# A change to a kernel

A Trainium2 kernel in raw Bass. Each change is traced through the code before it is run; then its result is given, and at the end why.

## The inputs

From the reference program:

~~~python
kernel_name = 'mk_vit_tower_d1_tok_img512_r4_a38f97'
~~~

The reference program's inputs, by name, type and shape:

~~~text
x: float32 [128, 64, 64, 3]
L0_tok_conv_w: float32 [16, 16, 15, 128]
L0_tok_conv_b: float32 [128]
L0_tok_gamma: float32 [128]
L0_tok_beta: float32 [128]
L0_tok_dense_w: float32 [128, 128]
L0_tok_dense_b: float32 [128]
L0_attn_wq: float32 [128, 128]
L0_attn_bq: float32 [128]
L0_attn_wk: float32 [128, 128]
L0_attn_bk: float32 [128]
L0_attn_wv: float32 [128, 128]
L0_attn_bv: float32 [128]
L0_attn_wg: float32 [128, 128]
L0_attn_bg: float32 [128]
L0_ffn_gate_w: float32 [64, 128]
L0_ffn_w1: float32 [64, 128, 64]
L0_ffn_w3: float32 [64, 128, 64]
L0_ffn_w2: float32 [64, 64, 128]
L0_ffn_sw1: float32 [128, 128]
L0_ffn_sw3: float32 [128, 128]
L0_ffn_sw2: float32 [128, 128]
~~~

## The kernel

This version passes the check below. Parts that the changes do not touch are left out, as marked.

~~~python
from contextlib import ExitStack
import numpy as np
import concourse.bass as bass
from concourse import mybir
F32 = mybir.dt.float32
BF16 = mybir.dt.bfloat16
I32 = mybir.dt.int32
U32 = mybir.dt.uint32
ALU = mybir.AluOpType
ACT = mybir.ActivationFunctionType
AX = mybir.AxisListType
P = 128
IMAGES, SIDE, CH = 128, 64, 3
PATCH = 16
GRID = SIDE // PATCH
T = GRID * GRID
TOKENS = IMAGES * T
NT = TOKENS // P
TG = 4
NG = NT // TG
GN = TG * P
TS = 2
NS = NT // TS
LATE = 5
GB = IMAGES // NG
KP = PATCH * PATCH * CH
NCH = KP // P
EDGE = PATCH * CH
HEADS = 8
HD = P // HEADS
QM = 4
NE = 64
TOPK = 2
CAP = 256
HID = 64
BLK = 128
EG = 4
NEG = NE // EG
NOV = 32
BIG = 1 << 20
LN_TOK, LN = 1e-3, 1e-5
ROUTE_SCALE = 2.5
ROWS = NE * CAP + NOV * BLK
assert (TOKENS * TOPK) // (BLK + 1) < NOV
def constants():
    ident = np.eye(P, dtype=np.float32)
    center = ident - np.float32(1.0 / P)
    gam = (1.0 - 2.0 ** (-5.0 - np.arange(HEADS, dtype=np.float32))).astype(np.float32)
    j, i = np.arange(P)[:, None], np.arange(P)[None, :]
    keep = (j // T == i // T) & (j >= i)
    decay = np.zeros((P, HEADS, P), np.float32)
# ... lines 52 to 54 left out
    before = (j < i).astype(np.float32)
# ... lines 56 to 60 left out
NC_CONST = 3 * P + 2 * NE + QM + HEADS * P
def tower(nc, xp, xe, wp, we, sq, w13, w2, vecs, rows, cst, out):
    ctx = ExitStack()
    with ctx:
        def sb(name, shape, dt=F32):
            return ctx.enter_context(nc.sbuf_tensor(name, shape, dt))
        def sem(name):
            return ctx.enter_context(nc.semaphore(name))
        buf = nc.dram_tensor("expert_rows", (ROWS, P), F32, kind="Internal").ap()
        C = sb("C", [P, NC_CONST])
# ... lines 71 to 75 left out
        head = C[:, 3 * P + 2 * NE:3 * P + 2 * NE + QM]
        decay = C[:, 3 * P + 2 * NE + QM:NC_CONST]
        V = sb("V", [P, 5])
        conv_b, gamma, beta, bq, bk = (V[:, n:n + 1] for n in range(5))
        R = sb("R", [P, 3 * P])
        vg_bias, dense_bias = R[:, 0:2 * P], R[:, 2 * P:3 * P]
        SQ = sb("SQ", [P, 8 * P + NE])
        dw, wq, wk, wvg, s1, s3, s2, gw = (SQ[:, a:b] for a, b in (
            (0, P), (P, 2 * P), (2 * P, 3 * P), (3 * P, 5 * P), (5 * P, 6 * P), (6 * P, 7 * P),
            (7 * P, 8 * P), (8 * P, 8 * P + NE)))
        WP = sb("WP", [P, 2, 5, NCH // 2, P])
        W = sb("W", [P, NCH, P])
        WE = sb("WE", [2 * EDGE, 2, P])
        gdw = sb("gdw", [P, P])
        WD = sb("WD", [P, P])
        betab = sb("betab", [P, P])
        cvec = sb("cvec", [P, P])
        bqm = sb("bqm", [P, QM])
        before = sb("before", [P, P], BF16)
        ones = sb("ones", [P, P], BF16)
        mhalf = sb("mhalf", [P, 1])
        FILLR = 16
        fill = sb("fill", [P, FILLR, P])
        XR = 8
        X = sb("X", [P, 2, NCH, GN])
        XE = sb("XE", [2 * EDGE, 2, 2, GN])
# ... lines 102 to 110 left out
        qm = sb("qm", [P, 2, QM, P])
        kT = sb("kT", [P, 2, 2, P])
        vg = sb("vg", [P, 4, 2 * P])
        ST = sb("ST", [P, 2, HEADS, P])
# ... lines 115 to 122 left out
        OH = sb("OH", [P, 4, TOPK, NE], BF16)
# ... lines 124 to 131 left out
        NW = 6
        NY = 4
# ... lines 134 to 138 left out
        hT = sb("hT", [P, 2, EG, BLK])
        ys = sb("ys", [P, NY, EG, P])
        shg = sb("shg", [P, TS * P])
        shT = sb("shT", [P, TS, P])
        ovv = sb("ovv", [P, NE])
        ovw = sb("ovw", [P, NE])
        ovl = sb("ovl", [P, NOV])
        ovf = sb("ovf", [P, NOV])
        ovrow = sb("ovrow", [P, NOV], I32)
        ovexp = sb("ovexp", [P, NOV], I32)
        ovm = sb("ovm", [P, NOV])
        ova = sb("ova", [P, NOV])
        ovc = sb("ovc", [P, 8])
        ovs = sb("ovs", [P, 1])
        ovn = sb("ovn", [P, 1], I32)
        pr = X[:, :, :, :].rearrange("p a c n -> p (a c n)")[:, 0:NT * TOPK * P].rearrange(
            "p (t k d) -> p t k d", t=NT, k=TOPK)
        bank = [ctx.enter_context(nc.psum_tensor(f"bank{n}", [P, 512], F32)) for n in range(8)]
        CONV, A, TR, QK, VG, S0, S1, O = bank
        XT = A, S1
        GU = bank[2:4]
        Y = bank[4:6]
        SH1, SH3 = CONV[:, 0:TS * P], CONV[:, TS * P:2 * TS * P]
        c_in, v_in, r_in, sq_in, we_in = sem("c_in"), sem("v_in"), sem("r_in"), sem("sq_in"), sem("we_in")
        wp_in = [sem("wp_in0"), sem("wp_in1")]
        x_in = [[sem(f"x_in{n}_{part}") for part in range(3)] for n in range(2)]
        filled_tile, filled, pr_zeroed = sem("filled_tile"), sem("filled"), sem("pr_zeroed")
        spare_filled = sem("spare_filled")
        ones_set, kT_zeroed = sem("ones_set"), sem("kT_zeroed")
        w_ready, wd_in_ready, wd_ps, wd_ready, cvec_ready, bqm_ready, before_ready = (sem(n) for n in (
            "w_ready", "wd_in_ready", "wd_ps", "wd_ready", "cvec_ready", "bqm_ready", "before_ready"))
        conv_ps, yT_ready = sem("conv_ps"), sem("yT_ready")
        y_ps, ystat, r1_ready, h_ready, hstat, r2_ready = (sem(n) for n in (
            "y_ps", "ystat", "r1_ready", "h_ready", "hstat", "r2_ready"))
        xn_ready, xnT_ps, xnT_ready = sem("xn_ready"), sem("xnT_ps"), sem("xnT_ready")
        qk_ps, vg_ps, qk_ready, vg_ready, g_ready = (sem(n) for n in (
            "qk_ps", "vg_ps", "qk_ready", "vg_ready", "g_ready"))
        s_ps, st_ready, av_ps, av_read, h2stat, r3_ready, h2_ready = (sem(n) for n in (
            "s_ps", "st_ready", "av_ps", "av_read", "h2stat", "r3_ready", "h2_ready"))
        xf_ready, x2T_ps, x2T_ready, lg_ps, th_ready, oh_ready = (sem(n) for n in (
            "xf_ready", "x2T_ps", "x2T_ready", "lg_ps", "th_ready", "oh_ready"))
        acc_ready, pos_ps, pos_read, slot_ready = (sem(n) for n in (
            "acc_ready", "pos_ps", "pos_read", "slot_ready"))
        sent = [sem(f"sent{n}") for n in range(XR)]
        dve_step, pool_step = sem("dve_step"), sem("pool_step")
        count_ps, list_ready = sem("count_ps"), sem("list_ready")
        xb_in = [sem(f"xb_in{n}") for n in range(NW + 1)]
        ew_in = [sem(f"ew_in{n}") for n in range(NW + 1)]
        xbT_ps, xbT_ready, gu_ps, gs_ready, hT_ready, ey_ps, ys_ready = (sem(n) for n in (
            "xbT_ps", "xbT_ready", "gu_ps", "gs_ready", "hT_ready", "ey_ps", "ys_ready"))
        put = [sem(f"put{n}") for n in range(NY)]
        sh_ps, shg_ready, shT_ready, so_ps, so_ready = (sem(n) for n in (
            "sh_ps", "shg_ready", "shT_ready", "so_ps", "so_ready"))
        pr_in = [sem(f"pr_in{n}") for n in range(NS)]
        fin_ready, stored = sem("fin_ready"), sem("stored")
        block = ctx.enter_context(nc.Block())
        NB = NEG + 1
        OVER = NEG - NY
        def group(i):
            return i if i < OVER else i - 1
        def loaded(i):
            return (NW, EG) if i == OVER else (group(i) % NW, group(i) // NW + 1)
        def run_before(g):
            return g + 1 if g < OVER else g + 2
        def stores(i):
            return sum(EG if j == OVER else 1 for j in range(i % NY, min(i, NB), NY))
        MORE = NOV // EG - 1
        LAST = NT + 5
        SHARED = [TG * (NG - 1) - 1 + p for p in range(LATE)]
        assert all(i >= TS * p + TS + 3 for p, i in enumerate(SHARED)) and SHARED[-1] + 1 < LAST
        FILLS = NE * CAP // P // FILLR
        SPARES = NOV * BLK // P // FILLR
        assert FILLS * FILLR * P == NE * CAP and SPARES * FILLR * P == NOV * BLK
        def first_blocks(g):
            return buf[g * EG * CAP:(g + 1) * EG * CAP].rearrange("(e s) w -> s e w", e=EG)[0:BLK]
        @block.sync
        def _(sp):
            HC = NCH // 2
            def load_group(g):
                if g >= 2:
                    sp.wait_ge(conv_ps, g - 1)
                for n in range(2):
                    if g == 0:
                        sp.dma_start(WP[:, n], wp[n]).then_inc(wp_in[n], 16)
                    sp.dma_start(X[:, g % 2, n * HC:(n + 1) * HC], xp[g, :, n * HC:(n + 1) * HC]
                                 ).then_inc(x_in[g % 2][n], 16)
                sp.dma_start(XE[:, g % 2], xe[g]).then_inc(x_in[g % 2][2], 16)
            load_group(0)
            sp.dma_start(WE[:, :, :], we.rearrange("(c k) d -> k c d", k=2 * EDGE)).then_inc(we_in, 16)
            sp.dma_start(V[:, :], vecs).then_inc(v_in, 16)
            sp.dma_start(SQ[:, :], sq).then_inc(sq_in, 16)
            sp.dma_start(C[:, :], cst).then_inc(c_in, 16)
            sp.dma_start(R[:, :], rows.partition_broadcast(P)).then_inc(r_in, 16)
            load_group(1)
            sp.wait_ge(filled_tile, 1)
            main = buf[0:NE * CAP].rearrange("(p r) w -> p r w", p=P)
            spare = buf[NE * CAP:].rearrange("(p r) w -> p r w", p=P)
            for n in range(FILLS):
                if n == 3:
                    load_group(2)
                sp.dma_start(main[:, n * FILLR:(n + 1) * FILLR], fill[:, :, :]).then_inc(filled, 16)
            load_group(3)
            for n in range(SPARES):
                sp.dma_start(spare[:, n * FILLR:(n + 1) * FILLR], fill[:, :, :]).then_inc(spare_filled, 16)
            def load_weights(g):
                if g >= NW:
                    sp.wait_ge(ey_ps, run_before(g - NW))
                sp.dma_start(w13s[:, g % NW], w13[g * EG:(g + 1) * EG].rearrange("e d n -> d e n")
                             ).then_inc(ew_in[g % NW], 16)
                sp.dma_start(w2s[HID:P, g % NW], w2[g * EG:(g + 1) * EG].rearrange("e d n -> d e n")
                             ).then_inc(ew_in[g % NW], 16)
            def load_rows(g):
                if g >= NW:
                    sp.wait_ge(xbT_ps, run_before(g - NW))
                sp.dma_start(xb[:, g % NW], first_blocks(g)).then_inc(xb_in[g % NW], 16)
            def load_overflow(n, e):
                row = sp.value_load(ovrow[0:1, bass.ds(n * EG + e, 1)], min_val=0,
                                    max_val=NE * CAP + (NOV - 1) * BLK)
                sp.dma_start(xb[:, NW, e], buf[bass.ds(row, BLK), :]).then_inc(xb_in[NW], 16)
                exp = sp.value_load(ovexp[0:1, bass.ds(n * EG + e, 1)], min_val=0, max_val=NE - 1)
                sp.dma_start(w13s[:, NW, e],
                             w13[bass.ds(exp, 1)].rearrange("e d n -> (e d) n")).then_inc(ew_in[NW], 16)
                sp.dma_start(w2s[HID:P, NW, e],
                             w2[bass.ds(exp, 1)].rearrange("e d n -> (e d) n")).then_inc(ew_in[NW], 16)
            for q in range(NW):
                load_weights(q)
            for n in range(XR):
                sp.wait_ge(sent[n], 16 * TOPK * (NT // XR))
            for q in range(NW):
                load_rows(q)
            sp.wait_ge(list_ready, 1)
            sp.wait_ge(spare_filled, 16 * SPARES)
            for g in range(NW, NEG):
                if (g - NW) % 2 == 0 and (g - NW) // 2 < EG:
                    load_overflow(0, (g - NW) // 2)
                load_weights(g)
                load_rows(g)
            more = sp.value_load(ovn[0:1, 0:1], min_val=0, max_val=NOV // EG - 1)
            for n in range(MORE):
                with sp.If(more > n):
                    sp.wait_ge(ey_ps, NB + n)
                    for e in range(EG):
                        load_overflow(n + 1, e)
            ov = out.rearrange("(t p) d -> p t d", p=P)
            for p in range(NS):
                sp.wait_ge(fin_ready, p + 1)
                sp.dma_start(ov[:, p * TS:(p + 1) * TS], h[:, p * TS:(p + 1) * TS]).then_inc(stored, 16)
            sp.wait_ge(stored, 16 * NS)
        @block.tensor
        def _(pe):
            HC = NCH // 2
            def conv(g, j):
                if j % HC == 0:
                    pe.wait_ge(x_in[g % 2][j // HC], 16 * (g // 2 + 1))
                    if g == 0 and j < NCH:
                        pe.wait_ge(w_ready, j // HC + 1)
                    if g == 0 and j == NCH:
                        pe.wait_ge(we_in, 16)
                if j == 0 and g >= 1:
                    pe.wait_ge(yT_ready, g)
                if j < NCH:
                    w, x = W[:, j], X[:, g % 2, j]
                else:
                    w, x = WE[:, j - NCH], XE[:, g % 2, j - NCH]
                mm = nc.tensor.matmul(CONV[:, :], w, x, start=(j == 0), stop=(j == NCH + 1))
                if j == NCH + 1:
                    mm.then_inc(conv_ps, 1)
            def embed(t):
                pe.wait_ge(yT_ready, t // TG + 1)
                if t >= 1:
                    pe.wait_ge(h_ready, t)
                y = yT[:, t // TG % 2, t % TG * P:(t % TG + 1) * P]
                nc.tensor.transpose(A[:, 0:P], y, ident)
                nc.tensor.matmul(A[:, P:2 * P], y, WD[:, :], start=True, stop=True).then_inc(y_ps, 1)
            def turn_xn(t):
                pe.wait_ge(xn_ready, t + 1)
                if t >= 4:
                    pe.wait_ge(x2T_ready, t - 3)
                nc.tensor.transpose(TR[:, 0:P], xn[:, t % 2], ident).then_inc(xnT_ps, 1)
            def project(t):
                pe.wait_ge(xnT_ready, t + 1)
                if t >= 1:
                    pe.wait_ge(qk_ready, t)
                nc.tensor.matmul(QK[:, 0:P], wq, xnT[:, t % 2], start=True, stop=True)
                nc.tensor.matmul(QK[:, P:2 * P], wk, xnT[:, t % 2], start=True, stop=True).then_inc(qk_ps, 1)
                if t >= 1:
                    pe.wait_ge(vg_ready, t)
                nc.tensor.matmul(VG[:, 0:2 * P], xnT[:, t % 2], wvg, start=True, stop=True).then_inc(vg_ps, 1)
            def scores(t):
                pe.wait_ge(qk_ready, t + 1)
                if t >= 1:
                    pe.wait_ge(st_ready, 2 * t)
                for n, s in enumerate((S0, S1)):
                    mm = nc.tensor.matmul(s[:, :], kT[:, t % 2, n], qm[:, t % 2].rearrange("p a i -> p (a i)"),
                                          start=True, stop=True)
                mm.then_inc(s_ps, 1)
            def attend(t, n):
                if n == 0:
                    pe.wait_ge(vg_ready, t + 1)
                    if t >= 2:
                        pe.wait_ge(th_ready, t - 1)
                pe.wait_ge(st_ready, 2 * t + n + 1)
                for hh in range(n * QM, (n + 1) * QM):
                    mm = nc.tensor.matmul(O[:, hh * HD:(hh + 1) * HD], ST[:, t % 2, hh],
                                          vg[:, t % 4, hh * HD:(hh + 1) * HD], start=True, stop=True)
                if n == 1:
                    mm.then_inc(av_ps, 1)
            def places(t):
                pe.wait_ge(oh_ready, t + 1)
# ... lines 348 to 350 left out
                if t >= 1:
                    pe.wait_ge(acc_ready, t)
                pe.wait_ge(av_read, min(t + 3, NT))
                pe.wait_ge(th_ready, t + 1)
                for k in range(TOPK):
                    mm = nc.tensor.matmul(O[:, 0:NE], before[:, :], OH[:, t % 4, k],
                                          start=(k == 0), stop=(t == 0 and k == TOPK - 1))
                if t >= 1:
                    mm = nc.tensor.matmul(O[:, 0:NE], ones[:, :], acc[:, t % 3], start=False, stop=True)
                mm.then_inc(pos_ps, 1)
            def turn_xf(t):
                pe.wait_ge(xf_ready, t + 1)
                pe.wait_ge(xnT_ready, min(t + 4, NT))
                nc.tensor.transpose(TR[:, 0:P], xrow[:, t % XR], ident).then_inc(x2T_ps, 1)
            def logits(t):
                pe.wait_ge(x2T_ready, t + 1)
                if t >= 1:
                    pe.wait_ge(pos_read, t)
                pe.wait_ge(av_read, min(t + 2, NT))
                nc.tensor.matmul(O[:, 0:NE], x2T[:, t], gw, start=True, stop=True).then_inc(lg_ps, 1)
            def shared_up(p):
                pe.wait_ge(x2T_ready, TS * (p + 1))
                if p == 0:
                    pe.wait_ge(yT_ready, NG)
                else:
                    pe.wait_ge(so_ready, p)
                x = x2T[:, p * TS:(p + 1) * TS].rearrange("p t n -> p (t n)")
                nc.tensor.matmul(SH1, s1, x, start=True, stop=True)
                nc.tensor.matmul(SH3, s3, x, start=True, stop=True).then_inc(sh_ps, 1)
            def shared_down(p):
                pe.wait_ge(shT_ready, p + 1)
                for n in range(TS):
                    mm = nc.tensor.matmul(SH1[:, n * P:(n + 1) * P], shT[:, n], s2, start=True, stop=True)
                mm.then_inc(so_ps, 1)
            for j in range(NCH + 2):
                conv(0, j)
            pe.wait_ge(c_in, 16)
            pe.wait_ge(sq_in, 16)
            pe.wait_ge(wd_in_ready, 1)
            nc.tensor.matmul(QK[:, 0:P], center, gdw[:, :], start=True, stop=True)
            nc.tensor.matmul(VG[:, 0:P], betab[:, :], dw, start=True, stop=True).then_inc(wd_ps, 1)
            pe.wait_ge(wd_ready, 1)
            pe.wait_ge(cvec_ready, 1)
            def conv_step(i, n):
                g, j = (i + 1) // TG + 1, 2 * ((i + 1) % TG) + n
                if i == 0:
                    conv(g, n)
                if g < NG:
                    conv(g, j)
            embed(0)
            for i in range(LAST):
                if 0 <= i - 2 < NT:
                    scores(i - 2)
                if 0 <= i - 4 < NT:
                    turn_xf(i - 4)
                if 0 <= i - 3 < NT:
                    attend(i - 3, 0)
                if i - 1 in SHARED:
                    shared_down(SHARED.index(i - 1))
                if 0 <= i - 1 < NT:
                    project(i - 1)
                if 0 <= i - 3 < NT:
                    attend(i - 3, 1)
                conv_step(i, 0)
                if i in SHARED:
                    shared_up(SHARED.index(i))
# ... lines 417 to 426 left out
            pe.wait_ge(pos_read, NT)
            nc.tensor.matmul(O[:, 0:NE], ones[:, :], acc[:, NT % 3], start=True, stop=True).then_inc(count_ps, 1)
            def turn_rows(q, u, v=0, first=False, back=2):
                if not first:
                    pe.wait_ge(xbT_ready, q - back + 1)
                for e in range(EG):
                    mm = nc.tensor.transpose(XT[u][:, e * BLK:(e + 1) * BLK], xb[:, v, e], ident)
                mm.then_inc(xbT_ps, 1)
            def gate_up(q, u, v=0, first=False, back=2):
                if not first:
                    pe.wait_ge(hT_ready, q - back + 1)
                pe.wait_ge(xbT_ready, q + 1)
                for e in range(EG):
                    mm = nc.tensor.matmul(GU[u][:, e * BLK:(e + 1) * BLK], w13s[:, v, e], xbT[:, u, e],
                                          start=True, stop=True)
                mm.then_inc(gu_ps, 1)
            def down(q, u, v=0, first=False, back=2):
                if not first:
                    pe.wait_ge(ys_ready, q - back + 1)
                pe.wait_ge(hT_ready, q + 1)
                for e in range(EG):
                    mm = nc.tensor.matmul(Y[u][:, e * P:(e + 1) * P], hT[HID:P, u, e], w2s[HID:P, v, e],
                                          start=True, stop=True)
                mm.then_inc(ey_ps, 1)
            for i in range(NB + 2):
                if i < NB:
# ... lines 453 to 474 left out
        def _(act):
            def evac_y(g):
                act.wait_ge(conv_ps, g + 1)
                if g == 0:
                    act.wait_ge(v_in, 16)
                if g >= 2:
                    act.wait_ge(y_ps, TG * (g - 1))
                nc.scalar.activation(yT[:, g % 2].rearrange("d (b p) -> d b p", p=T),
                                     CONV[:, :].rearrange("d (p b) -> d b p", p=T),
                                     ACT.Identity, bias=conv_b).then_inc(yT_ready, 1)
            def evac_xn(t):
                act.wait_ge(xnT_ps, t + 1)
                if t >= 2:
                    act.wait_ge(vg_ps, t - 1)
                nc.scalar.activation(xnT[:, t % 2], TR[:, 0:P], ACT.Copy).then_inc(xnT_ready, 1)
            def evac_qk(t):
# ... lines 491 to 494 left out
                if t >= 2:
                    act.wait_ge(s_ps, t - 1)
                for m in range(QM):
                    nc.scalar.activation(qm[:, t % 2, m], QK[:, 0:P], ACT.Identity,
                                         bias=bqm[:, m:m + 1], scale=head[:, m:m + 1])
                for n in range(2):
                    own = slice(n * P // 2, (n + 1) * P // 2)
                    ins = nc.scalar.activation(kT[own, t % 2, n], QK[own, P:2 * P], ACT.Identity, bias=bk[own])
                ins.then_inc(qk_ready, 1)
            def gates(t):
                act.wait_ge(vg_ready, t + 1)
                nc.scalar.activation(vg[:, t % 4, P:2 * P], vg[:, t % 4, P:2 * P], ACT.Silu).then_inc(g_ready, 1)
            def evac_xf(t):
                act.wait_ge(x2T_ps, t + 1)
                nc.scalar.activation(x2T[:, t], TR[:, 0:P], ACT.Copy).then_inc(x2T_ready, 1)
            def tanhs(t):
                act.wait_ge(lg_ps, t + 1)
                if t >= 2:
                    act.wait_ge(oh_ready, t - 1)
                nc.scalar.activation(th[:, t % 2], O[:, 0:NE], ACT.Tanh, scale=0.5).then_inc(th_ready, 1)
            def shared_gate(p):
                act.wait_ge(sh_ps, p + 1)
                if p >= 1:
                    act.wait_ge(shT_ready, p)
                nc.scalar.activation(shg[:, :], SH1, ACT.Silu).then_inc(shg_ready, 1)
# ... lines 520 to 536 left out
            def evac_rows(q, u, v=0, first=False, back=2):
                act.wait_ge(xbT_ps, q + 1)
                if not first:
                    act.wait_ge(gu_ps, q - back + 1)
                nc.scalar.activation(xbT[:, u].rearrange("p e s -> p (e s)"), XT[u][:, :], ACT.Copy
                                     ).then_inc(xbT_ready, 1)
            def gate(q, u, v=0, first=False, back=2):
                act.wait_ge(gu_ps, q + 1)
                if not first:
                    act.wait_ge(hT_ready, q - back + 1)
                nc.scalar.activation(gs[HID:P, u], GU[u][0:HID, :], ACT.Silu).then_inc(gs_ready, 1)
            for i in range(NB + 1):
                if i < NB:
                    evac_rows(i, i % 2, first=i < 2)
                if 0 <= i - 1 < NB:
                    gate(i - 1, (i - 1) % 2, first=i - 1 < 2)
            for p in range(LATE, NS):
                shared_gate(p)
            more = act.value_load(ovn[0:1, 0:1], min_val=0, max_val=NOV // EG - 1)
            for n in range(MORE):
                with act.If(more > n):
                    evac_rows(n + NB, 0, back=1)
                    gate(n + NB, 0, back=1)
        @block.vector
        def _(dve):
            steps = [0]
            def own(ins):
                steps[0] += 1
                ins.then_inc(dve_step, 1)
                dve.wait_ge(dve_step, steps[0])
            HC = NCH // 2
            for n in range(2):
                dve.wait_ge(wp_in[n], 16)
                c = slice(n * HC, (n + 1) * HC)
                own(nc.vector.tensor_tensor(W[:, c], WP[:, n, 0], WP[:, n, 1], ALU.add))
                for s in range(2, 5):
                    ins = nc.vector.tensor_tensor(W[:, c], W[:, c], WP[:, n, s], ALU.add)
                    if s == 4:
                        ins.then_inc(w_ready, 1)
                    else:
                        own(ins)
            dve.wait_ge(v_in, 16)
            dve.wait_ge(sq_in, 16)
            nc.vector.tensor_scalar(gdw[:, :], dw, gamma, None, ALU.mult)
            nc.vector.tensor_copy(betab[:, :], beta.to_broadcast([P, P])).then_inc(wd_in_ready, 1)
            dve.wait_ge(c_in, 16)
            nc.vector.tensor_copy(before[:, :], before_f).then_inc(before_ready, 1)
            nc.vector.tensor_scalar(bqm[:, :], head, bq, None, ALU.mult).then_inc(bqm_ready, 1)
            dve.wait_ge(r_in, 16)
            dve.wait_ge(wd_ps, 1)
            nc.vector.tensor_tensor(cvec[:, :], VG[:, 0:P], dense_bias, ALU.add).then_inc(cvec_ready, 1)
            def step(ins):
                steps[0] += 1
                ins.then_inc(dve_step, 1)
                return steps[0]
# ... lines 592 to 636 left out
            def middle_steps(i):
                a, f = 0 <= i - 3 < NT, 0 <= i - 5 < NT
                t, u = i - 3, i - 5
                if a:
                    dve.wait_ge(av_ps, t + 1)
                    dve.wait_ge(g_ready, t + 1)
                    nc.vector.tensor_tensor(go[:, :], O[:, 0:P], vg[:, t % 4, P:2 * P], ALU.mult
                                            ).then_inc(av_read, 1)
                if a:
                    dve.wait_ge(av_read, t + 1)
                    nc.vector.tensor_tensor(h[:, t], h[:, t], go[:, :], ALU.add).then_inc(h2_ready, 1)
                if f:
# ... lines 649 to 670 left out
            def bias_vg(t):
                dve.wait_ge(vg_ps, t + 1)
                if t >= 4:
                    dve.wait_ge(av_ps, t - 3)
                nc.vector.tensor_tensor(vg[:, t % 4], VG[:, 0:2 * P], vg_bias, ALU.add).then_inc(vg_ready, 1)
            def norm_h(t):
                dve.wait_ge(r2_ready, t + 1)
                if t >= 2:
                    dve.wait_ge(xnT_ps, t - 1)
                nc.vector.tensor_scalar(xn[:, t % 2], h[:, t], mv2[:, t % 2, 0:1], rs2[:, t % 2],
                                        ALU.subtract, ALU.mult).then_inc(xn_ready, 1)
            def norm_h2(t):
                dve.wait_ge(r3_ready, t + 1)
                if t >= XR:
                    dve.wait_ge(sent[t % XR], 16 * TOPK * (t // XR))
                    dve.wait_ge(x2T_ps, t - XR + 1)
                nc.vector.tensor_scalar(xrow[:, t % XR], h[:, t], mv3[:, t % 2, 0:1], rs3[:, t % 2],
                                        ALU.subtract, ALU.mult).then_inc(xf_ready, 1)
            def decay_scores(t):
                dve.wait_ge(s_ps, t + 1)
                if t >= 2:
                    dve.wait_ge(av_ps, t - 1)
                for n, s in enumerate((S0, S1)):
                    nc.vector.tensor_tensor(
                        ST[:, t % 2, n * QM:(n + 1) * QM].rearrange("p a i -> p (a i)"), s[:, :],
                        decay[:, n * 512:(n + 1) * 512], ALU.mult).then_inc(st_ready, 1)
            def shared_hidden(p):
                dve.wait_ge(shg_ready, p + 1)
                if p >= 1:
                    dve.wait_ge(so_ps, p)
                nc.vector.tensor_tensor(shT[:, :].rearrange("p t n -> p (t n)"), SH3, shg[:, :],
                                        ALU.mult).then_inc(shT_ready, 1)
            def shared_add(p):
                dve.wait_ge(so_ps, p + 1)
                hp = h[:, p * TS:(p + 1) * TS].rearrange("p t n -> p (t n)")
                nc.vector.tensor_tensor(hp, SH1, hp, ALU.add).then_inc(so_ready, 1)
# ... lines 707 to 730 left out
            nc.vector.tensor_scalar(ovm[:, :], ovl[:, :], 0.5, None, ALU.is_gt)
            own(nc.vector.tensor_scalar(ova[:, :], expert[:, 0:NOV], -1.0, -float(BLK), ALU.add, ALU.mult))
            own(nc.vector.tensor_tensor(ovm[:, :], ovm[:, :], ova[:, :], ALU.mult))
            own(nc.vector.scalar_tensor_tensor(out=ovm[:, :], in0=expert[:, 0:NOV], scalar=float(BLK),
                                               in1=ovm[:, :], op0=ALU.mult, op1=ALU.add))
            nc.vector.scalar_tensor_tensor(out=ovrow[:, :], in0=ovf[:, :], scalar=float(CAP),
                                           in1=ovm[:, :], op0=ALU.mult, op1=ALU.add)
            nc.vector.tensor_scalar(ovexp[:, :], ovf[:, :], float(NE - 1), None, ALU.min)
            own(nc.vector.tensor_scalar(ovc[:, :], ovl[:, ::EG], 0.5, None, ALU.is_gt))
            own(nc.vector.tensor_reduce(ovs[:, :], ovc[:, 1:], AX.X, ALU.add))
            nc.vector.tensor_copy(ovn[:, :], ovs[:, :]).then_inc(list_ready, 1)
            def hidden(q, u, v=0, first=False, back=2):
                dve.wait_ge(gs_ready, q + 1)
                if not first:
                    dve.wait_ge(ey_ps, q - back + 1)
                nc.vector.tensor_tensor(hT[HID:P, u].rearrange("p e s -> p (e s)"), GU[u][HID:P, :],
                                        gs[HID:P, u], ALU.mult).then_inc(hT_ready, 1)
            def evac_out(q, u):
                dve.wait_ge(ey_ps, q + 1)
                z = q % NY if q < NB else 0
                if q >= NB:
                    dve.wait_ge(put[0], 16 * (stores(NY * NB) + (q - NB) * EG))
                elif q >= NY:
                    dve.wait_ge(put[z], 16 * stores(q))
                nc.vector.tensor_copy(ys[:, z].rearrange("p e n -> p (e n)"), Y[u][:, :]).then_inc(ys_ready, 1)
            for i in range(NB + 2):
                if 0 <= i - 1 < NB:
                    hidden(i - 1, (i - 1) % 2, first=i - 1 < 2)
                if 0 <= i - 2 < NB:
                    evac_out(i - 2, (i - 2) % 2)
            for p in range(LATE, NS):
                shared_hidden(p)
                shared_add(p)
            more = dve.value_load(ovn[0:1, 0:1], min_val=0, max_val=NOV // EG - 1)
            for n in range(MORE):
                with dve.If(more > n):
                    hidden(n + NB, 0, back=1)
                    evac_out(n + NB, 0)
            for p in range(NS):
                dve.wait_ge(pr_in[p], 16 * TOPK * TS)
# ... lines 771 to 781 left out
        def _(pool):
            steps = [0]
            def own(ins):
                steps[0] += 1
                ins.then_inc(pool_step, 1)
                pool.wait_ge(pool_step, steps[0])
            pool.memset(kT[:, :, :, :], 0.0).then_inc(kT_zeroed, 1)
            pool.memset(fill[:, :, :], 0.0).then_inc(filled_tile, 1)
            pool.memset(mhalf[:, :], -0.5)
# ... lines 791 to 793 left out
            def rstd(t, stat, eps, mv, ve, rs, ready):
                pool.wait_ge(stat, t + 1)
                own(pool.tensor_scalar(ve[:, t % 2], mv[:, t % 2, 1:2], 1.0, eps, ALU.mult, ALU.add))
                pool.tensor_tensor(rs[:, t % 2], ve[:, t % 2], mhalf[:, :], ALU.pow).then_inc(ready, 1)
            def accumulate(t):
                pool.wait_ge(oh_ready, t + 1)
                if t >= 2:
                    pool.wait_ge(pos_ps, t - 1)
                own(pool.tensor_tensor(acc[:, (t + 1) % 3], acc[:, t % 3], OH[:, t % 4, 0], ALU.add))
                pool.tensor_tensor(acc[:, (t + 1) % 3], acc[:, (t + 1) % 3], OH[:, t % 4, 1], ALU.add
                                   ).then_inc(acc_ready, 1)
                pool.wait_ge(acc_ready, t + 1)
            def send(t, k):
                pool.wait_ge(slot_ready, t + 1)
                pool.wait_ge(xf_ready, t + 1)
                if t == 0:
                    pool.wait_ge(filled, 16 * FILLS)
                pool.indirect_dma_start(
                    buf, bass.IndirectOffsetOnAxis(ap=slots[:, k, t:t + 1], axis=0),
                    xrow[:, t % XR], None, bounds_check=NE * CAP - 1, oob_is_err=False
                ).then_inc(sent[t % XR], 16)
            for i in range(LAST):
# ... lines 816 to 822 left out
                    rstd(i, hstat, LN, mv2, ve2, rs2, r2_ready)
                if 0 <= i - 6 < NT:
                    send(i - 6, 1)
                if 0 <= i - 3 < NT:
                    rstd(i - 3, h2stat, LN, mv3, ve3, rs3, r3_ready)
            for k in range(TOPK):
                send(NT - 1, k)
            pool.wait_ge(conv_ps, NG)
            pool.memset(pr[:, :, :, :], 0.0).then_inc(pr_zeroed, 1)
            def store_rows(q, z):
                pool.wait_ge(ys_ready, q + 1)
                if q < NB and q != OVER:
                    pool.dma_start(first_blocks(group(q)), ys[:, z]).then_inc(put[z], 16)
                else:
                    n = 0 if q == OVER else q - NB + 1
                    for e in range(EG):
                        row = pool.value_load(ovrow[0:1, bass.ds(n * EG + e, 1)], min_val=0,
                                              max_val=NE * CAP + (NOV - 1) * BLK)
                        pool.dma_start(buf[bass.ds(row, BLK), :], ys[:, z, e]).then_inc(put[z], 16)
            for q in range(NB):
                store_rows(q, q % NY)
            more = pool.value_load(ovn[0:1, 0:1], min_val=0, max_val=NOV // EG - 1)
            for n in range(MORE):
                with pool.If(more > n):
                    store_rows(n + NB, 0)
                    pool.wait_ge(put[0], 16 * (stores(NY * NB) + (n + 1) * EG))
            for z in range(NY):
                pool.wait_ge(put[z], 16 * stores(NY * NB + z))
            pool.wait_ge(pr_zeroed, 1)
            for t in range(NT):
                for k in range(TOPK):
                    pool.indirect_dma_start(
                        pr[:, t, k], None, buf,
                        bass.IndirectOffsetOnAxis(ap=slots[:, k, t:t + 1], axis=0),
                        bounds_check=NE * CAP - 1, oob_is_err=False).then_inc(pr_in[t // TS], 16)
def kernel(x, L0_tok_conv_w, L0_tok_conv_b, L0_tok_gamma, L0_tok_beta, L0_tok_dense_w, L0_tok_dense_b,
           L0_attn_wq, L0_attn_bq, L0_attn_wk, L0_attn_bk, L0_attn_wv, L0_attn_bv, L0_attn_wg, L0_attn_bg,
# ... lines 860 to 862 left out
    x = np.asarray(x)
    img = x.reshape(NG, GB, GRID, PATCH, GRID, PATCH, CH).transpose(0, 3, 5, 6, 2, 4, 1)
    xp = np.ascontiguousarray(img).reshape(NG, NCH, P, GN).transpose(0, 2, 1, 3)
    xe = np.zeros((NG, 4, EDGE, GRID, GRID, GB), x.dtype)
    xe[:, 0, :, 1:] = img[:, PATCH - 1].reshape(NG, EDGE, GRID, GRID, GB)[:, :, :-1]
    xe[:, 1, :, :-1] = img[:, 0].reshape(NG, EDGE, GRID, GRID, GB)[:, :, 1:]
    xe[:, 2, :, :, 1:] = img[:, :, PATCH - 1].reshape(NG, EDGE, GRID, GRID, GB)[:, :, :, :-1]
    xe[:, 3, :, :, :-1] = img[:, :, 0].reshape(NG, EDGE, GRID, GRID, GB)[:, :, :, 1:]
    xe = xe.reshape(NG, 2, 2 * EDGE, GN).transpose(0, 2, 1, 3)
    cw = np.asarray(L0_tok_conv_w).reshape(PATCH, PATCH, 5, CH, P)
    wp = np.zeros((5, PATCH, PATCH, CH, P), cw.dtype)
    wp[0] = cw[:, :, 0]
    wp[1, :, :-1] = cw[:, 1:, 1]
    wp[2, :, 1:] = cw[:, :-1, 2]
    wp[3, :-1] = cw[1:, :, 3]
    wp[4, 1:] = cw[:-1, :, 4]
    wp = wp.reshape(5, 2, NCH // 2, P, P).transpose(1, 3, 0, 2, 4)
    we = np.concatenate([cw[0, :, 3].reshape(EDGE, P), cw[PATCH - 1, :, 4].reshape(EDGE, P),
                         cw[:, 0, 1].reshape(EDGE, P), cw[:, PATCH - 1, 2].reshape(EDGE, P)])
    sq = np.concatenate([np.asarray(L0_tok_dense_w), np.asarray(L0_attn_wq).T, np.asarray(L0_attn_wk).T,
                         np.asarray(L0_attn_wv).T, np.asarray(L0_attn_wg).T, np.asarray(L0_ffn_sw1),
                         np.asarray(L0_ffn_sw3), np.asarray(L0_ffn_sw2), np.asarray(L0_ffn_gate_w).T], 1)
    w13 = np.concatenate([np.asarray(L0_ffn_w1), np.asarray(L0_ffn_w3)], 2)
    vecs = np.stack([np.asarray(v) for v in (L0_tok_conv_b, L0_tok_gamma, L0_tok_beta, L0_attn_bq, L0_attn_bk)], 1)
    rows = np.concatenate([np.asarray(L0_attn_bv), np.asarray(L0_attn_bg), np.asarray(L0_tok_dense_b)])
    cst = constants()
    nc = bacc.Bacc("TRN2", target_bir_lowering=False, num_devices=1)
    arrays, args = {}, []
    for name, a in (("xp", xp), ("xe", xe), ("wp", wp), ("we", we), ("sq", sq), ("w13", w13),
                    ("w2", np.asarray(L0_ffn_w2)), ("vecs", vecs), ("rows", rows), ("cst", cst)):
        a = np.ascontiguousarray(a)
        arrays[name] = a
        args.append(nc.dram_tensor(name, a.shape, mybir.dt.from_np(a.dtype), kind="ExternalInput").ap())
    res = nc.dram_tensor("out", (TOKENS, P), F32, kind="ExternalOutput").ap()
    tower(nc, *args, res)
    r = run_bass_kernel_spmd(nc, [arrays], core_ids=[0])
    return np.asarray(r.results[0]["out"]).reshape(IMAGES, T, P)
~~~

## The check

Each version is built for the chip and then run in the instruction-level simulator with its race detector on. The run must end, and the outputs must be finite and agree with the reference within bounds. A version can fail by a data race, a semaphore race, a deadlock, NaN or inf, wrong values, a read of memory that it has not written, or a refusal by the build. The simulator fills memory that was never written with NaN and refuses most reads of bytes that still belong to an earlier tile. The race detector takes semaphore waits and drains, with what follows from them, as order. Queue order serves between TensorE's matmuls and transposes, except in the row-tile case below; on another engine it does not order a compute instruction's write after an earlier compute instruction's read, whatever the distance. It also counts as data races, when nothing orders them, two engines on one PSUM bank and 32-partition quadrant, reads included; two matmuls from different row tiles of one tiling mode into one bank and quadrant; and two Pool instructions in which different Q7 cores both read or both write the same 16 partitions, the cores being counted from each operand's start partition. A wait on an engine's compute instruction covers its earlier compute instructions. Most reads of SBUF or PSUM bytes last written under another tensor's name are refused, padding included.

## Change 1, to the kernel above

~~~diff
--- before.py
+++ after.py
@@ -21,10 +21,12 @@
 GN = TG * P
 TS = 2
 NS = NT // TS
-LATE = 5
+LATE = 6
 GB = IMAGES // NG
 KP = PATCH * PATCH * CH
 NCH = KP // P
+NL = 3
+HC = NCH // NL
 EDGE = PATCH * CH
 HEADS = 8
 HD = P // HEADS
@@ -83,7 +85,7 @@
         dw, wq, wk, wvg, s1, s3, s2, gw = (SQ[:, a:b] for a, b in (
             (0, P), (P, 2 * P), (2 * P, 3 * P), (3 * P, 5 * P), (5 * P, 6 * P), (6 * P, 7 * P),
             (7 * P, 8 * P), (8 * P, 8 * P + NE)))
-        WP = sb("WP", [P, 2, 5, NCH // 2, P])
+        WP = sb("WP", [P, NL, 5, HC, P])
         W = sb("W", [P, NCH, P])
         WE = sb("WE", [2 * EDGE, 2, P])
         gdw = sb("gdw", [P, P])
@@ -159,9 +161,10 @@
         GU = bank[2:4]
         Y = bank[4:6]
         SH1, SH3 = CONV[:, 0:TS * P], CONV[:, TS * P:2 * TS * P]
-        c_in, v_in, r_in, sq_in, we_in = sem("c_in"), sem("v_in"), sem("r_in"), sem("sq_in"), sem("we_in")
-        wp_in = [sem("wp_in0"), sem("wp_in1")]
-        x_in = [[sem(f"x_in{n}_{part}") for part in range(3)] for n in range(2)]
+        c_in, decay_in, v_in, r_in, sq_in, we_in = (sem(n) for n in (
+            "c_in", "decay_in", "v_in", "r_in", "sq_in", "we_in"))
+        wp_in = [sem(f"wp_in{n}") for n in range(NL)]
+        x_in = [[sem(f"x_in{n}_{part}") for part in range(NL + 1)] for n in range(2)]
         filled_tile, filled, pr_zeroed = sem("filled_tile"), sem("filled"), sem("pr_zeroed")
         spare_filled = sem("spare_filled")
         ones_set, kT_zeroed = sem("ones_set"), sem("kT_zeroed")
@@ -186,7 +189,7 @@
         ew_in = [sem(f"ew_in{n}") for n in range(NW + 1)]
         xbT_ps, xbT_ready, gu_ps, gs_ready, hT_ready, ey_ps, ys_ready = (sem(n) for n in (
             "xbT_ps", "xbT_ready", "gu_ps", "gs_ready", "hT_ready", "ey_ps", "ys_ready"))
-        put = [sem(f"put{n}") for n in range(NY)]
+        put, put_over = [sem(f"put{n}") for n in range(NY)], sem("put_over")
         sh_ps, shg_ready, shT_ready, so_ps, so_ready = (sem(n) for n in (
             "sh_ps", "shg_ready", "shT_ready", "so_ps", "so_ready"))
         pr_in = [sem(f"pr_in{n}") for n in range(NS)]
@@ -201,7 +204,7 @@
         def run_before(g):
             return g + 1 if g < OVER else g + 2
         def stores(i):
-            return sum(EG if j == OVER else 1 for j in range(i % NY, min(i, NB), NY))
+            return sum(j != OVER for j in range(i % NY, min(i, NB), NY))
         MORE = NOV // EG - 1
         LAST = NT + 5
         SHARED = [TG * (NG - 1) - 1 + p for p in range(LATE)]
@@ -213,23 +216,23 @@
             return buf[g * EG * CAP:(g + 1) * EG * CAP].rearrange("(e s) w -> s e w", e=EG)[0:BLK]
         @block.sync
         def _(sp):
-            HC = NCH // 2
             def load_group(g):
                 if g >= 2:
                     sp.wait_ge(conv_ps, g - 1)
-                for n in range(2):
+                for n in range(NL):
                     if g == 0:
                         sp.dma_start(WP[:, n], wp[n]).then_inc(wp_in[n], 16)
                     sp.dma_start(X[:, g % 2, n * HC:(n + 1) * HC], xp[g, :, n * HC:(n + 1) * HC]
                                  ).then_inc(x_in[g % 2][n], 16)
-                sp.dma_start(XE[:, g % 2], xe[g]).then_inc(x_in[g % 2][2], 16)
+                sp.dma_start(XE[:, g % 2], xe[g]).then_inc(x_in[g % 2][NL], 16)
             load_group(0)
             sp.dma_start(WE[:, :, :], we.rearrange("(c k) d -> k c d", k=2 * EDGE)).then_inc(we_in, 16)
             sp.dma_start(V[:, :], vecs).then_inc(v_in, 16)
             sp.dma_start(SQ[:, :], sq).then_inc(sq_in, 16)
-            sp.dma_start(C[:, :], cst).then_inc(c_in, 16)
+            sp.dma_start(C[:, 0:NC_CONST - HEADS * P], cst[:, 0:NC_CONST - HEADS * P]).then_inc(c_in, 16)
             sp.dma_start(R[:, :], rows.partition_broadcast(P)).then_inc(r_in, 16)
             load_group(1)
+            sp.dma_start(decay, cst[:, NC_CONST - HEADS * P:]).then_inc(decay_in, 16)
             sp.wait_ge(filled_tile, 1)
             main = buf[0:NE * CAP].rearrange("(p r) w -> p r w", p=P)
             spare = buf[NE * CAP:].rearrange("(p r) w -> p r w", p=P)
@@ -260,6 +263,13 @@
                              w13[bass.ds(exp, 1)].rearrange("e d n -> (e d) n")).then_inc(ew_in[NW], 16)
                 sp.dma_start(w2s[HID:P, NW, e],
                              w2[bass.ds(exp, 1)].rearrange("e d n -> (e d) n")).then_inc(ew_in[NW], 16)
+            def store_overflow(n, q):
+                z = q % NY if q < NB else 0
+                sp.wait_ge(ys_ready, q + 1)
+                for e in range(EG):
+                    row = sp.value_load(ovrow[0:1, bass.ds(n * EG + e, 1)], min_val=0,
+                                        max_val=NE * CAP + (NOV - 1) * BLK)
+                    sp.dma_start(buf[bass.ds(row, BLK), :], ys[:, z, e]).then_inc(put_over, 16)
             for q in range(NW):
                 load_weights(q)
             for n in range(XR):
@@ -273,12 +283,14 @@
                     load_overflow(0, (g - NW) // 2)
                 load_weights(g)
                 load_rows(g)
+            store_overflow(0, OVER)
             more = sp.value_load(ovn[0:1, 0:1], min_val=0, max_val=NOV // EG - 1)
             for n in range(MORE):
                 with sp.If(more > n):
                     sp.wait_ge(ey_ps, NB + n)
                     for e in range(EG):
                         load_overflow(n + 1, e)
+                    store_overflow(n + 1, NB + n)
             ov = out.rearrange("(t p) d -> p t d", p=P)
             for p in range(NS):
                 sp.wait_ge(fin_ready, p + 1)
@@ -286,7 +298,6 @@
             sp.wait_ge(stored, 16 * NS)
         @block.tensor
         def _(pe):
-            HC = NCH // 2
             def conv(g, j):
                 if j % HC == 0:
                     pe.wait_ge(x_in[g % 2][j // HC], 16 * (g // 2 + 1))
@@ -324,14 +335,15 @@
                 if t >= 1:
                     pe.wait_ge(vg_ready, t)
                 nc.tensor.matmul(VG[:, 0:2 * P], xnT[:, t % 2], wvg, start=True, stop=True).then_inc(vg_ps, 1)
-            def scores(t):
-                pe.wait_ge(qk_ready, t + 1)
-                if t >= 1:
-                    pe.wait_ge(st_ready, 2 * t)
-                for n, s in enumerate((S0, S1)):
-                    mm = nc.tensor.matmul(s[:, :], kT[:, t % 2, n], qm[:, t % 2].rearrange("p a i -> p (a i)"),
-                                          start=True, stop=True)
-                mm.then_inc(s_ps, 1)
+            def scores(t, n):
+                if n == 0:
+                    pe.wait_ge(qk_ready, t + 1)
+                    if t >= 1:
+                        pe.wait_ge(st_ready, 2 * t)
+                mm = nc.tensor.matmul((S0, S1)[n][:, :], kT[:, t % 2, n], qm[:, t % 2].rearrange("p a i -> p (a i)"),
+                                      start=True, stop=True)
+                if n == 1:
+                    mm.then_inc(s_ps, 1)
             def attend(t, n):
                 if n == 0:
                     pe.wait_ge(vg_ready, t + 1)
@@ -400,11 +412,13 @@
             embed(0)
             for i in range(LAST):
                 if 0 <= i - 2 < NT:
-                    scores(i - 2)
+                    scores(i - 2, 0)
+                if 0 <= i - 3 < NT:
+                    attend(i - 3, 0)
+                if 0 <= i - 2 < NT:
+                    scores(i - 2, 1)
                 if 0 <= i - 4 < NT:
                     turn_xf(i - 4)
-                if 0 <= i - 3 < NT:
-                    attend(i - 3, 0)
                 if i - 1 in SHARED:
                     shared_down(SHARED.index(i - 1))
                 if 0 <= i - 1 < NT:
@@ -564,8 +578,7 @@
                 steps[0] += 1
                 ins.then_inc(dve_step, 1)
                 dve.wait_ge(dve_step, steps[0])
-            HC = NCH // 2
-            for n in range(2):
+            for n in range(NL):
                 dve.wait_ge(wp_in[n], 16)
                 c = slice(n * HC, (n + 1) * HC)
                 own(nc.vector.tensor_tensor(W[:, c], WP[:, n, 0], WP[:, n, 1], ALU.add))
@@ -688,6 +701,8 @@
                                         ALU.subtract, ALU.mult).then_inc(xf_ready, 1)
             def decay_scores(t):
                 dve.wait_ge(s_ps, t + 1)
+                if t == 0:
+                    dve.wait_ge(decay_in, 16)
                 if t >= 2:
                     dve.wait_ge(av_ps, t - 1)
                 for n, s in enumerate((S0, S1)):
@@ -748,10 +763,10 @@
             def evac_out(q, u):
                 dve.wait_ge(ey_ps, q + 1)
                 z = q % NY if q < NB else 0
-                if q >= NB:
-                    dve.wait_ge(put[0], 16 * (stores(NY * NB) + (q - NB) * EG))
-                elif q >= NY:
-                    dve.wait_ge(put[z], 16 * stores(q))
+                if q >= NY:
+                    dve.wait_ge(put[z], 16 * (stores(q) if q < NB else stores(NY * NB)))
+                if q >= NB or q == OVER + NY:
+                    dve.wait_ge(put_over, 16 * EG * max(q - NB + 1, 1))
                 nc.vector.tensor_copy(ys[:, z].rearrange("p e n -> p (e n)"), Y[u][:, :]).then_inc(ys_ready, 1)
             for i in range(NB + 2):
                 if 0 <= i - 1 < NB:
@@ -829,23 +844,15 @@
                 send(NT - 1, k)
             pool.wait_ge(conv_ps, NG)
             pool.memset(pr[:, :, :, :], 0.0).then_inc(pr_zeroed, 1)
-            def store_rows(q, z):
-                pool.wait_ge(ys_ready, q + 1)
-                if q < NB and q != OVER:
-                    pool.dma_start(first_blocks(group(q)), ys[:, z]).then_inc(put[z], 16)
-                else:
-                    n = 0 if q == OVER else q - NB + 1
-                    for e in range(EG):
-                        row = pool.value_load(ovrow[0:1, bass.ds(n * EG + e, 1)], min_val=0,
-                                              max_val=NE * CAP + (NOV - 1) * BLK)
-                        pool.dma_start(buf[bass.ds(row, BLK), :], ys[:, z, e]).then_inc(put[z], 16)
             for q in range(NB):
-                store_rows(q, q % NY)
+                if q != OVER:
+                    pool.wait_ge(ys_ready, q + 1)
+                    pool.dma_start(first_blocks(group(q)), ys[:, q % NY]).then_inc(put[q % NY], 16)
             more = pool.value_load(ovn[0:1, 0:1], min_val=0, max_val=NOV // EG - 1)
             for n in range(MORE):
                 with pool.If(more > n):
-                    store_rows(n + NB, 0)
-                    pool.wait_ge(put[0], 16 * (stores(NY * NB) + (n + 1) * EG))
+                    pool.wait_ge(put_over, 16 * EG * (n + 2))
+            pool.wait_ge(put_over, 16 * EG)
             for z in range(NY):
                 pool.wait_ge(put[z], 16 * stores(NY * NB + z))
             pool.wait_ge(pr_zeroed, 1)
@@ -876,7 +883,7 @@
     wp[2, :, 1:] = cw[:, :-1, 2]
     wp[3, :-1] = cw[1:, :, 3]
     wp[4, 1:] = cw[:-1, :, 4]
-    wp = wp.reshape(5, 2, NCH // 2, P, P).transpose(1, 3, 0, 2, 4)
+    wp = wp.reshape(5, NL, HC, P, P).transpose(1, 3, 0, 2, 4)
     we = np.concatenate([cw[0, :, 3].reshape(EDGE, P), cw[PATCH - 1, :, 4].reshape(EDGE, P),
                          cw[:, 0, 1].reshape(EDGE, P), cw[:, PATCH - 1, 2].reshape(EDGE, P)])
     sq = np.concatenate([np.asarray(L0_tok_dense_w), np.asarray(L0_attn_wq).T, np.asarray(L0_attn_wk).T,
~~~

### Trace

**Step 1. The hunks.**
- Constants: `LATE` 5→6; new module names `NL = 3`, `HC = NCH // NL`.
- `WP` becomes `[P, NL, 5, HC, P]`.
- Semaphores: new `decay_in`, a third `wp_in`, `x_in` 2×4, new `put_over`.
- `stores` counts only runs other than `OVER`.
- SP: three loads of X/WP per group; `C` split in two, `decay` loaded after `load_group(1)`; `store_overflow` added at two places.
- PE: `scores(t, n)` split, `attend(i-3, 0)` between the halves, `turn_xf` after them (banks S0, S1, O, TR).
- DVE: weight sum loops over `NL`; `decay_scores` waits `decay_in`; `evac_out` waits changed.
- Pool: overflow stores removed, waits on `put_over` added.
- Host: `wp.reshape(5, NL, HC, P, P)`.

**Step 2. Chunking by three.** NCH = 768/128 = 6, so HC = 2. `WP` holds 3·5·2·128 elements, the same total as 2·5·3·128. The host array after `transpose(1, 3, 0, 2, 4)` is [3, 128, 5, 2, 128], so `wp[n]` is [128, 5, 2, 128] and matches `WP[:, n]`. DVE writes W[:, 0:2], 2:4, 4:6, each with one `w_ready`.
In `conv(0, j)` the waits fall at j = 0, 2, 4, 6: `x_in[0][0..3]` ≥ 16, and `w_ready` ≥ 1, 2, 3 for j < 6. j = 6 waits `x_in[0][3]`, which is XE's semaphore `x_in[g % 2][NL]`, and `we_in`. Group 3 waits 16·2 on `x_in[1][*]`; the load of group 3 waits `conv_ps` ≥ 2, so old and new increments do not mix.
At i = 0 `conv_step` issues conv(1,0), conv(1,2), conv(1,1), conv(1,3). Chunk 1 follows the wait in conv(1,0), chunk 3 the wait in conv(1,2). Only j = 0 has `start`, and it is first. The later trips (i = 3: g = 2, j = 0, 1) run in order. The removed local `HC` lines are replaced by the module name. Sound.

**Step 3. Split constants.** NC_CONST − HEADS·P = 3P + 2NE + QM = 516. `decay` is columns 516 to 1540, exactly the second DMA. Is `decay` read before it arrives? The printed reader is `decay_scores`, which at t = 0 waits `decay_in` ≥ 16. The DMA sits behind no unsatisfied wait: load_group(1) does not wait. `head`, in `bqm`, is under `c_in`. Constants derived in the left-out lines lie in the first 516 columns by the layout printed.

**Step 4. Semaphore budget.** Counting the declarations gives 111 before and 116 after, under the 256 of the Trainium skill's overview page.

**Step 5. The reordered attention: data.** scores(t,0) waits `qk_ready` t+1 and `st_ready` 2t, both before either bank is written; scores(t,1) follows on the same queue. `s_ps` sits on the second matmul, and matmuls complete in program order by the Trainium skill's TensorE page, so it covers both banks. All these matmuls span full rows, so no row-tile question arises. `attend(.,0)` keeps its own waits on O; S1 and O are different banks.

**Step 6. The reordered attention: deadlock.** The second scores half of tile i−2 and turn_xf(i−4) now stand behind attend(i−3,0), with waits `vg_ready` i−2, `th_ready` i−4 and `st_ready` 2(i−3)+1. The vg wait was met in iteration i−1 by project(i−2), which waits `vg_ready` i−2. The st wait is weaker than that of scores(i−2,0). The remaining one is `th_ready` i−4, the tanh of tile i−5. Its logits wait x2T_ready i−4, from turn_xf(i−5) in the previous iteration. `logits(t)` waits av_read t+2, so the earliest place it fits is iteration t+4, here i−1, before this point.
tanhs(i−5) also waits `oh_ready` i−6, tile i−7, an older result. A cycle would need ACT to place evac_xf(i−4) ahead of tanhs(i−5); evac_qk(i−1) ahead of it would have hung before too. ACT's loop order is among lines left out, so this corner cannot be closed fully, though nothing printed shows a cycle.

**Step 7. LATE = 6.** NT = 16, NG = 4, so SHARED = 11..16. The assertion needs i ≥ 2p+5: for p = 5, 16 ≥ 15; and 17 < LAST = 21. shared_up(5) needs x2T_ready 12, from turn_xf(11) in iteration 15. It waits `so_ready` 5 for the CONV bank. shared_add(5) writes h tiles 10 and 11: does it overtake norm_h2(11)'s read? `so_ps` 6 follows shared_up(5), x2T_ready 12, turn_xf(11) and `xf_ready` 12, which norm_h2 increments. Ordered. The tails on ACT and DVE start at `LATE`; PE's tail is left out.

**Step 8. Overflow stores: counts.** NEG = 16, NB = 17, NY = 4, OVER = 12, slot 0.
- q = 4: stores = 1 (run 0). q = 12: runs 0, 4, 8 = 3, wait 48.
- q = 16: runs 0, 4, 8 = 3, and `q == OVER + NY` waits `put_over` ≥ 64, which is run 12's four DMAs. SP's read of ys slot 0 is therefore over before DVE rewrites it.
- q = 17: `stores(68)` = 4 (0, 4, 8, 16), wait 64; `put_over` ≥ 64. q = 18: `put_over` ≥ 128, run 17's stores. q = 23: 448.
- Pool's end: put[z] ≥ 64 for each z; each slot has four stores. Correct.

**Step 9. Can increments of two batches mix on `put_over`?** The DMA page warns that two DMAs sharing a semaphore can satisfy a partial count. Here the wait is for the whole batch of four, and batch 1 is issued only after `ys_ready` ≥ 18, which evac_out(17) gives after `put_over` ≥ 64. Batch 2 likewise follows 128. No later increment can fill an earlier wait. Pool waits 64·(n+2) for n < more, and 64 in any case; the last batch is 7, matched by n = 6. The same argument covers `put[0]`.

**Step 10. DRAM order.** SP has waited all `sent` and `spare_filled` before storing; `filled` precedes `sent` through Pool's wait. Rows in a flagged entry are f·256 + 128, second blocks; others are spare rows. Pool writes first blocks, so the two writers are disjoint. The load of the same rows precedes the store through xb, PE and `ys_ready`. Pool's gather stands after every put wait.
The new stores are F32 to F32 from SP with no cast, legal for HWDGE. `ovrow` is read after `list_ready`. Pool's remaining read of `ovn` follows `ys_ready` waits, later on DVE than `list_ready`.

**Step 11. SP blocking.** store_overflow(0, 12) waits `ys_ready` 13. All loads through g = 15 and the four overflow loads are already issued, so DVE can reach 13. evac_out(16) then waits on SP, which waits on nothing later. In the conditional part SP waits `ey_ps` 17: down(16), needing `ys_ready` 15 by its back of 2, then loads, then waits `ys_ready` 18, which needs only batch 0. No cycle.

**Step 12. Forecast.** The riskiest new access is DVE's rewrite of ys slot 0 at run 16 against SP's overflow store; `if q >= NB or q == OVER + NY` closes it. The one residue is the unseen ACT order around the tanh, a possible deadlock only. No printed line gives a fault, so a pass is expected.

Verdict before the run: it passes the check (chance of passing: 87 in 100).

### Result

The version failed with a data race.

~~~text
PsumBankConflict: PSUM bank conflict (core 0): PE WRITE(bank7) and the earlier DVE READ(bank7) both use PSUM bank 7, partitions 0-31, and nothing orders them: the earlier instruction is DVE instruction #49 and engine PE is only synchronized with DVE instructions through #47.
Prior Instruction I-3627 : DVE TensorTensor wait:S[g_ready]>=1 out=[dt.float32@go_set:[[128, 128], [1, 128]]] in=[dt.float32@bank7_set:[[512, 128], [1, 128]], dt.float32@vg_set+128:[[1024, 128], [1, 128]]] op=AluOpType.mult  update:S[av_read]++1
Current Instruction I-1849 :  PE Matmult wait:S[st_ready]>=3 out=[dt.float32@bank7_set:[[512, 128], [1, 16]]] in=[dt.float32@vg_set+256:[[1024, 128], [1, 16]], dt.float32@ST_set+1024:[[2048, 128], [1, 128]]] start_tensor_calc=True stop_tensor_calc=True tile_size=(128, 128) tile_position=(0, 0) 
~~~

## Trying a fix

The message sets PE's write of bank 7, which is `O`, against DVE's earlier read of it. PE's `S[st_ready]>=3`, `vg_set+256` and `ST_set+1024` name `attend(1, 0)`; DVE's instruction #49, with `S[g_ready]>=1`, is the `go` product of tile 0. PE is synchronized only through #47. Before the change `turn_xf(0)` stood ahead of `attend(1, 0)`, and its `xf_ready` 1 came from tile 0's normalisation, behind that read. Moving `attend(i - 3, 0)` above `turn_xf(i - 4)` removed this order. From t = 2 the wait `th_ready` t-1 implies `logits(t - 2)`, which waited `av_read` t and `pos_read` t-2; at t = 1 nothing replaces it. A repair can supply `av_read` t before the first write of `O`. Placing it in `attend` keeps the new order of the halves.

~~~diff
--- before.py
+++ after.py
@@ -348,4 +348,6 @@
                 if n == 0:
                     pe.wait_ge(vg_ready, t + 1)
+                    if t >= 1:
+                        pe.wait_ge(av_read, t)
                     if t >= 2:
                         pe.wait_ge(th_ready, t - 1)
~~~

The wait `av_read` t covers DVE's read of tile t-1 before `attend(t, 0)` writes `O`; later tiles already had it through `logits`. Its increment needs `av_ps` t and `g_ready` t, whose PE work precedes this point, and the old order held the stronger `xf_ready` wait here, so a new deadlock is unlikely. No semaphore or space is added. The remaining risk is a second fault hidden behind this early one, in left-out loop order or the overflow stores. Chance of passing: 88 in 100.

The patched version passed the check.

The run confirms that the wait on `av_read` removes the reported conflict and that no second fault shows in the check; the patched version was not run on a chip. It cures the fault: only `attend(1, 0)` gains order, since from t = 2 the wait repeats what `th_ready` already carried. Nothing of the change is given up. The pass covers all hunks together and proves none of them alone.

## Why change 1 failed

A bank reuse needs an order from the earlier reader to the new writer, and in the passing kernel a neighbour supplied it: the `xf_ready` wait in `turn_xf(i - 4)` stood ahead of `attend(i - 3, 0)` on PE's queue. `attend` itself did not wait for the reader at t = 1. That `norm_h2(0)`, which gives `xf_ready` 1, comes after the read follows from its data: it normalises the `h` to which the `go` product was added. The statistics between the two are in lines left out.

A chip is exposed too (not run): the matmul may overwrite columns not yet read, and the Trainium skill's PSUM page says that a TensorE write meeting a VectorE read in one bank and quadrant raises `PSUM_COLLISION` and can return wrong data.

The trace in hindsight. Step 5 went wrong: "`attend(.,0)` keeps its own waits on O". Those waits were `vg_ready`, `st_ready` and, only `if t >= 2`, `th_ready`. None names `av_read`, and it was assumed that they covered the previous tile's read of `O`. Step 6 even derived that `logits` waits av_read t+2, but used it only against deadlock and never ran t = 1. Listing what `turn_xf(0)` had supplied to `attend(1, 0)` would have shown the gap. Whether the `st_ready` waits cover the read turns on DVE's issue order, which the message settles; the step should have left that open instead of closing it.

Step 12's "No printed line gives a fault" falls with it. The corner that step 6 left open was about deadlock, which is not the reported fault, and the patched version ran to its end. The semaphore total of 111 to 116 recounts correctly, and so do the `put_over` thresholds.

To carry over. When a block on an engine's queue is moved ahead of another that contains waits, list every wait it no longer follows and re-prove each order that such a wait may have carried, the reuse of a PSUM bank or buffer against its earlier reader included. Take the first trips separately where guards such as `if t >= 2` drop a wait.
